# A change to a kernel

A Trainium2 kernel in raw Bass. Each change is traced through the code before it is run; then its result is given, and at the end why.

## The inputs

From the reference program:

~~~python
kernel_name = 'mk_decoder_postln_d2_seqx_r4_3dfd7f'
~~~

The reference program's inputs, by name, type and shape:

~~~text
x: float32 [4, 512, 512]
ctx_2048: float32 [4, 512, 512]
L0_attn_W_in: float32 [512, 1536]
L0_attn_b_in: float32 [1536]
L0_attn_W_out: float32 [512, 512]
L0_attn_b_out: float32 [512]
L0_attn_gamma: float32 [512]
L0_attn_beta: float32 [512]
L0_ffn_gate_w: float32 [512, 64]
L0_ffn_gate_proj_w: float32 [64, 512, 192]
L0_ffn_up_proj_w: float32 [64, 512, 192]
L0_ffn_down_proj_w: float32 [64, 192, 512]
L1_attn_w_qkv: float32 [1536, 512]
L1_attn_b_qkv: float32 [1536]
L1_attn_w_out: float32 [512, 512]
L1_attn_b_out: float32 [512]
L1_xattn_w: float32 [512]
L1_xattn_u: float32 [512]
L1_ffn_gate_weight: float32 [128, 512]
L1_ffn_gate_up_proj: float32 [48, 384, 512]
L1_ffn_down_proj: float32 [48, 512, 192]
L1_ffn_old_to_new: int32 [128]
~~~

## The kernel

This version passes the check below. Parts that the changes do not touch are left out, as marked.

~~~python
from contextlib import ExitStack
import concourse.bass as bass
from concourse import mybir
ALU = mybir.AluOpType
ACT = mybir.ActivationFunctionType
AX = mybir.AxisListType
F32 = mybir.dt.float32
F32R = mybir.dt.float32r
BF16 = mybir.dt.bfloat16
I32 = mybir.dt.int32
U32 = mybir.dt.uint32
P = 128
B, S, D = 4, 512, 512
# ... lines 14 to 51 left out
    def wait(self, n=None):
# ... lines 53 to 78 left out
        self.nc, self.asked, self.there, self.before = nc, asked, there, before
# ... lines 80 to 931 left out
def experts(nc, d, s, which):
# ... lines 933 to 938 left out
    with ctx:
# ... lines 940 to 993 left out
        s_g = s["gathered"][which]
# ... lines 995 to 1048 left out
        def _(pool):
# ... lines 1050 to 1057 left out
            def gather(t):
                nc.gpsimd.indirect_dma_start(
                    out=xg[:, t % G, :], out_offset=None, in_=x,
                    in_offset=bass.IndirectOffsetOnAxis(ap=ids[:, t:t + 1].bitcast(U32), axis=0),
                    bounds_check=TOK + 15, oob_is_err=False).then_inc(s_g[t % G], 16)
# ... lines 1063 to 1085 left out
            for q in range(G):
                pool.wait_ge(s_g[q], n_steps * 16 + (32 if q < LEAD - G else 16))
# ... lines 1088 to 1243 left out
        def _(pe):
# ... lines 1245 to 1278 left out
            def transpose_x(q, g):
                pe.wait_ge(s_g[q], g * 16 + 16)
# ... lines 1281 to 1295 left out
            def down(t, q, r):
                pe.wait_ge(s_hTl, t + 1)
                pe.wait_ge(s_dl, r * 2 + 2)
                pe.wait_ge(s_ye, t + 1)
                n = r % NB
                upper, lower, rest = (w[:, bass.ds(n, 1), :].rearrange("p a n -> p (a n)") for w in (wd_h, wd_l, wd_r))
                nc.tensor.matmul(yp[:, q, :], hT_h[:, q, 0:P], upper, start=True, stop=False)
                nc.tensor.matmul(yp[:, q, :], hT_l[:, q, 0:P], upper, start=False, stop=False)
                nc.tensor.matmul(yp[:, q, :], hT_h[:, q, 0:P], lower, start=False, stop=False)
                nc.tensor.matmul(yp[:, q, :], hT_h[:, q, P:2 * P], rest, start=False, stop=False)
                nc.tensor.matmul(yp[:, q, :], hT_l[:, q, P:2 * P], rest, start=False, stop=True).then_inc(s_y, 1)
            r, _ = ranks(pe, 0, 1)
            transpose_x(0, 0)
            transpose_x(1, 0)
            gate_up(0, 0, r[0])
            transpose_x(2, 0)
            gate_up(1, 1, r[1])
            transpose_h(0, 0)
            with pe.Fori(0, steps) as g:
                with pe.If(g < n_steps):
                    r, _ = ranks(pe, g * G, G + 1)
                    for q in range(G):
                        transpose_x((q + 3) % G, g + (q + 3) // G)
                        gate_up(g * G + q + 2, q % 2, r[q + 2])
                        transpose_h(g * G + q + 1, (q + 1) % 2)
                        down(g * G + q, q % 2, r[q])
def kept_experts(nc, d, s):
    x, acc = d["x5"], (d["acc1"], d["odd1"])
    wgu_d, wd_d = d["wgu1"], d["wd1"]
    ctx = ExitStack()
    with ctx:
        sb, ps, sem = alloc(nc, ctx)
        wgu = sb("wgu_sbk", [P, NF, KC, 2 * INTER])
        wd = sb("wd_sbk", [P, NF, 2, D])
        wgu_h = sb("wgu_hk", [P, NF, KC, 2 * INTER], F32R)
        wgu_l = sb("wgu_lk", [P, NF, KC, 2 * INTER], F32R)
        wd_h = sb("wd_hk", [P, NF, D], F32R)
        wd_l = sb("wd_lk", [P, NF, D], F32R)
        wd_r = sb("wd_rk", [P, NF, D], F32R)
        xg = sb("xgk", [P, GK, D])
        xT_h = sb("xgT_hk", [P, 2, KC, CAP], F32R)
        xT_l = sb("xgT_lk", [P, 2, KC, CAP], F32R)
        sg = sb("sgk", [P, 2, 2, CAP])
        h = sb("hk", [P, 2, 2, CAP])
        h_h = sb("h_hk", [P, 2, 2, CAP], F32R)
        h_l = sb("h_lk", [P, 2, 2, CAP], F32R)
        ysb = sb("ysbk", [P, G, D])
        ids, wts = s["ids"], s["wts"]
        tpx = ps("tpxk", [P, 2, 512])
        gu = ps("guk", [P, 2, 2, 512])
        yp = ps("ypk", [P, 2, 512])
        s_clear = sem("rows_cleared")
        s_wt = [sem(f"expert_loaded{n}") for n in range(2)]
        s_wh = sem("expert_upper")
        s_gl = sem("gate_up_lower")
        s_dl = sem("down_lower")
        s_g = s["gathered"][1]
        s_add = s["added"][1]
        s_xT = sem("x_transposed")
        s_xTh = sem("xT_upper")
        s_xTl = sem("xT_lower")
        s_gu = sem("gate_up_product")
        s_sg = sem("silu_ready")
        s_h = sem("h_ready")
        s_hh = sem("h_upper")
        s_hl = sem("h_lower")
        s_y = sem("down_product")
        s_ye = sem("y_taken")
        block = ctx.enter_context(nc.Block(no_gpsimd_drain=True))
        rounds = T1 // ROUND
        def rows(t):
            return IR if t % 2 else P
        def in_rounds(eng, step):
            step(0, True, False)
            with eng.Fori(1, rounds - 1) as g:
                step(g, False, False)
            step(rounds - 1, False, True)
        @block.sync
        def _(sp):
            for e in range(E1):
# ... lines 1376 to 1381 stand in the diff
                sp.dma_start(wgu[:, n, :, :], wgu_d[e * P:(e + 1) * P, :, :]).then_inc(s_wt[e % 2], 16)
                sp.dma_start(wd[:, n, 0, :], wd_d[e * INTER:e * INTER + P, :]).then_inc(s_wt[e % 2], 16)
                sp.dma_start(wd[0:IR, n, 1, :], wd_d[e * INTER + P:(e + 1) * INTER, :]).then_inc(s_wt[e % 2], 16)
        @block.gpsimd
        def _(pool):
            def gather(t):
                if t >= GK:
                    pool.wait_ge(s_xT, t - GK + 1)
                elif t % 2 == 0:
                    pool.wait_ge(s_clear, t // 2 + 1)
                nc.gpsimd.indirect_dma_start(
                    out=xg[0:rows(t), t % GK, :], out_offset=None, in_=x,
                    in_offset=bass.IndirectOffsetOnAxis(ap=ids[0:rows(t), t:t + 1].bitcast(U32), axis=0),
                    bounds_check=TOK + 15, oob_is_err=False).then_inc(s_g[t // 2 % NF], 16)
            def scatter_add(t):
                if t >= 2:
                    pool.wait_ge(s_add[t % 2], (t // 2) * 16)
                pool.wait_ge(s_ye, t + 3)
                nc.gpsimd.indirect_dma_start(
                    out=acc[t % 2], out_offset=bass.IndirectOffsetOnAxis(ap=ids[0:rows(t), t:t + 1].bitcast(U32), axis=0),
                    in_=ysb[0:rows(t), t % G, :], in_offset=None, bounds_check=TOK + 15, oob_is_err=False,
                    compute_op=ALU.add).then_inc(s_add[t % 2], 16)
            for t in range(GK):
                gather(t)
            for t in range(GK, AHEADK):
                gather(t)
            for t in range(T1):
                scatter_add(t)
                if t + AHEADK < T1:
                    gather(t + AHEADK)
            for n in range(2):
                pool.wait_ge(s_add[n], T1 // 2 * 16)
        @block.scalar
        def _(act):
            act.sem_inc(s_ye, 2)
            def gate_up_upper(g, n, reused):
                act.wait_ge(s_wt[n % 2], (g * (NF // 2) + n // 2) * 48 + 48)
                if reused:
                    act.wait_ge(s_gu, g * ROUND + (2 * n + 2 - ROUND))
                nc.scalar.copy(wgu_h[:, n, :, :], wgu[:, n, :, :]).then_inc(s_wh, 1)
            def down_upper(g, n, reused):
                act.wait_ge(s_wt[n % 2], (g * (NF // 2) + n // 2) * 48 + 48)
                if reused:
                    act.wait_ge(s_y, g * ROUND + (2 * n + 3 - ROUND))
                nc.scalar.copy(wd_h[:, n, :], wd[:, n, 0, :]).then_inc(s_wh, 1)
                nc.scalar.copy(wd_r[0:IR, n, :], wd[0:IR, n, 1, :]).then_inc(s_wh, 1)
            def copy_xT(g, n):
                act.wait_ge(s_xT, g * ROUND + 2 * n + 1)
                nc.scalar.copy(xT_h[:, n % 2, :, 0:P], tpx[:, 0, :].rearrange("p (k m) -> p k m", m=P)).then_inc(s_xTh, 1)
                act.wait_ge(s_xT, g * ROUND + 2 * n + 2)
                nc.scalar.copy(xT_h[:, n % 2, :, P:CAP],
                               tpx[:, 1, :].rearrange("p (k m) -> p k m", m=P)[:, :, 0:IR]).then_inc(s_xTh, 1)
            def silu(g, n):
                act.wait_ge(s_gu, g * ROUND + 2 * n + 1)
                nc.scalar.activation(sg[:, n % 2, 0, :], gu[:, n % 2, 0, 0:CAP], ACT.Silu).then_inc(s_sg, 1)
                act.wait_ge(s_gu, g * ROUND + 2 * n + 2)
                nc.scalar.activation(sg[IR:P, n % 2, 1, :], gu[0:IR, n % 2, 1, 0:CAP], ACT.Silu).then_inc(s_sg, 1)
            def h_upper(g, n):
                act.wait_ge(s_h, g * ROUND + 2 * n + 1)
                nc.scalar.copy(h_h[:, n % 2, 0, :], h[:, n % 2, 0, :]).then_inc(s_hh, 1)
            def rest_upper(g, n):
                act.wait_ge(s_h, g * ROUND + 2 * n + 2)
                nc.scalar.copy(h_h[IR:P, n % 2, 1, :], h[IR:P, n % 2, 1, :]).then_inc(s_hh, 1)
            def weighted(g, q, reused):
                act.wait_ge(s_y, g * ROUND + q + 2)
                if reused:
                    act.wait_ge(s_add[q % 2], g * (8 * ROUND) + (q // 2) * 16 - 16)
                m = IR if q % 2 else P
                nc.scalar.activation(ysb[0:m, q % G, :], yp[0:m, q % 2, :], ACT.Copy,
                                     scale=wts[0:m, bass.ds(g * ROUND + q, 1)]).then_inc(s_ye, 1)
            def step(g, first, last):
                for n in range(NF):
                    if not (last and n + 2 >= NF):
                        copy_xT(g + (n + 2) // NF, (n + 2) % NF)
                    if not (last and n + 3 >= NF):
                        gate_up_upper(g + (n + 3) // NF, (n + 3) % NF, not first or n + 3 >= NF)
                        down_upper(g + (n + 3) // NF, (n + 3) % NF, not first or n + 3 >= NF)
                    if not (last and n + 1 >= NF):
                        silu(g + (n + 1) // NF, (n + 1) % NF)
                        h_upper(g + (n + 1) // NF, (n + 1) % NF)
# ... lines 1462 to 1526 left out
        def _(pe):
            pe.sem_inc(s_y, 1)
            ident = s["ident"]
            def transpose_x(g, n, taken):
                pe.wait_ge(s_g[n], g * 32 + 32)
# ... lines 1532 to 2527 left out
        s.update(ids=sb("idsk", [P, T1], I32), wts=sb("wtsk", [P, T1]))
# ... lines 2529 to 2585 left out
~~~

## The check

Each version is built for the chip and then run in the instruction-level simulator with its race detector on. The run must end, and the outputs must be finite and agree with the reference within bounds. A version can fail by a data race, a semaphore race, a deadlock, NaN or inf, wrong values, a read of memory that it has not written, or a refusal by the build. The simulator fills memory that was never written with NaN and refuses most reads of bytes that still belong to an earlier tile.

## Change 1, to the kernel above

~~~diff
--- before.py
+++ after.py
@@ -1376,6 +1376,9 @@
                 n = e % NF
                 if e >= 2:
                     sp.wait_ge(s_wt[e % 2], e // 2 * 48)
+                if e == 2:
+                    for m in range(2):
+                        sp.wait_ge(s_g[m], 32)
                 if e >= NF:
                     sp.wait_ge(s_gl, e - NF + 1)
                     sp.wait_ge(s_dl, (e - NF) * 2 + 2)
~~~

### Trace

1. The single hunk sits in `sync` of `kept_experts`, inside the Python loop over `e`. At `e == 2` it adds two SP waits, `s_g[0] >= 32` and `s_g[1] >= 32`. They stand after the `s_wt` wait and before expert 2's three loads. No buffer, bank, shape, index or increment changes.

2. Names and range. `s_g = s["gathered"][1]` is bound in the same function, so the SP body can use it. The pool increments `s_g[t // 2 % NF]` and PE waits on `s_g[n]`. Since `gate_up_upper` asks for `(n + 3) // NF`, `NF // 2` and slots `n % NF`, indices 0 and 1 are ordinary slots. `e` and `m` are Python integers and `e` is a separate name from `m`, so `n = e % NF` survives the inner loop. A wait on SP is a legal instruction there; `sp.wait_ge` already stands on the line before.

3. Can the values be reached? `gather(0)` and `gather(1)` each add 16 to `s_g[0]`, giving 32. `gather(2)` and `gather(3)` add 16 each to `s_g[1]`, giving 32. The threshold equals PE's own `pe.wait_ge(s_g[n], g * 32 + 32)` at g = 0, which also fixes the starting value as zero for this function.

4. Can those gathers depend on expert 2's load, closing a cycle? Pool runs `gather(0)`, `gather(1)`, `gather(2)`, `gather(3)` before any scatter, provided the first two loops cover them. For these four gathers, where `t < GK`, the only waits are `s_clear >= 1` at t = 0 and `s_clear >= 2` at t = 2. If GK were as small as 2, t = 2 and 3 would wait for `s_xT >= 1` and `2`, the transposes of expert 0, which need `s_g[0]` and the two halves `tpx[:, 0]`, `tpx[:, 1]`. Expert 2's weights appear in neither path so far as the lines print. The values of GK and AHEADK are left out.

5. Who raises `s_clear`? Its engine's body is left out. The pool waits on it before the first gathers, and its name is `rows_cleared`. For a cycle, the second clear would have to stand behind work on expert 2's weights. No printed line puts it there: the printed scalar lines do not increment `s_clear`, and experts 0 and 1 are still loaded without the new wait. This order is not printed, so it remains a residual doubt.

6. Could the scalar engine block the gathers? A prologue of scalar copies may ask for expert 2 through `s_wt[0] >= 96`, which now comes later. The steady code has `gate_up_upper(g + (n + 3) // NF, ...)`, three ahead. A scalar wait there delays `copy_xT`, but gathers 0 to 3 do not wait on `s_xTh`. PE must in any case see `s_g[1] >= 32` before it transposes expert 1's rows, and expert 1's progress is not a source for these four gathers. The chain is gathers, then SP, then expert 2, then scalar: one direction.

7. Does a wait of 32 mix increments? Two DMAs share one semaphore, and the Trainium skill warns that partial completions of a later DMA may fill an earlier count. Here 32 is the full sum of both, so it means both landed unless a third gather joins early. The next user of `s_g[0]` is t = 2·NF, and of `s_g[1]` t = 2·NF + 2. If GK ≤ 2·NF, `pool.wait_ge(s_xT, t - GK + 1)` needs the transposes of an earlier tile; at t = 2·NF with GK = 2·NF that is tile 0, which PE transposes only after `s_g[0] >= 32`. For t = 2·NF + 2 it is tile 2, after `s_g[1] >= 32`. Should GK be larger, PE's identical threshold would be exposed in the same way; GK is not printed. The increments meeting 32 are then fixed. SP's wait also publishes nothing and reads no gathered byte, so a late SP is harmless: the count only rises.

8. Does the delay upset the loads? Order at `e == 2` is: `s_wt[0] >= 48`, the new waits, then three loads into slot 2 raising `s_wt[0]` to 96. At `e == 3`, `s_wt[1] >= 48`, unchanged. At `e == NF` the `s_gl` and `s_dl` guards still stand. At the last `e`, `e // 2 * 48` is unchanged. Every reader of the weights waits on `s_wt`, directly as in `act.wait_ge(s_wt[n % 2], ...)` or through an engine that did, so lateness costs only time.

9. Weighing. The added waits only strengthen order. The riskiest new access is the `s_g[1] >= 32` wait, closed by `gather(2)` and `gather(3)`, which pool issues before any scatter and which depend only on `s_clear` or early transposes. A deadlock through the unseen clears is the remaining possibility. The forecast is a pass, with somewhat later weight loads.

Verdict before the run: it passes the check (chance of passing: 91 in 100).

### Result

The version passed the check. It also gave the right result on a Trainium2 chip.

## Why change 1 passed

A near version failed with a data race:

~~~text
RaceCondition: Single-core race (core 0)
WRITE(wgu_sbk) without proper synchronization with prior op WRITE(wgu_sbk) that updates expert_loaded1 to 16, but this WRITE only waited on expert_loaded1 >= 0. Both are SDMA packets (numbered per (queue, engine) ring, over the whole run, in the order their producers registered them): prior is packets on HWDGE queue of SP (qSPDynamicHW) engines 0,1,2,3,4,5,6,7,8,9,10,11,12,13,14,15 (#265 on engine 0); current is packets on HWDGE queue of SP (qSPDynamicHW) engines 0,1,2,3,4,5,6,7,8,9,10,11,12,13,14,15 (#268 on engine 0): same ring (engine 0), but no packet from #265 up to (not including) #268 c [cut]
[cut]
~~~

From that version to this one:

~~~diff
--- before.py
+++ after.py
@@ -1378,6 +1378,6 @@
                     sp.wait_ge(s_wt[e % 2], e // 2 * 48)
                 if e == 2:
-                    for n in range(2):
-                        sp.wait_ge(s_g[n], 32)
+                    for m in range(2):
+                        sp.wait_ge(s_g[m], 32)
                 if e >= NF:
                     sp.wait_ge(s_gl, e - NF + 1)
~~~

The easiest place to break was the name of the inner loop's variable. `n = e % NF` is set before the `if e == 2` block and used after it in `wgu[:, n, :, :]`, `wd[:, n, 0, :]` and `wd[0:IR, n, 1, :]`. A Python `for` rebinds its variable in the enclosing scope. `for m in range(2):` leaves `n` alone, so expert 2 keeps its own slot.

The near version wrote `for n in range(2):`, which leaves `n` at 1. Expert 2's loads then aim at slot 1, into which expert 1 has just started loading. The only load wait there, `sp.wait_ge(s_wt[e % 2], e // 2 * 48)`, is `s_wt[0] >= 48`, which covers expert 0. The message agrees: a write of `wgu_sbk` against a prior write that takes `expert_loaded1` to 16, with only `expert_loaded1 >= 0` waited for. Packets #265 and #268 are likely the `wgu` loads of experts 1 and 2, three loads apart.

The deciding rule, Python rebinding, comes from the code. The Trainium skill adds that DMAs on one engine and queue are not ordered in their writes. The waits themselves can be met: gathers 0 to 3 give 32 on each of `s_g[0]` and `s_g[1]`.

The trace in hindsight. The forecast was right. Step 2 decided it with "`n = e % NF` survives the inner loop". Its stated ground, that `e` is a separate name from `m`, is not the operative one: what matters is that `m` differs from `n`. Steps 3 and 4 close the waits with the right counts, 32 from two gathers each.

Step 9 names the `s_g[1]` wait as riskiest; the near version shows the loop name was the riskier place. Step 5 rested on the unprinted raiser of `s_clear`, steps 4 and 7 on the unprinted GK, and step 8's "Every reader of the weights" on unprinted engines. The pass and the chip's right result settle the deadlock doubt for this version.

To carry over. When a change adds a Python loop inside a body that emits instructions, check that its variable does not rebind an index used further down, here the slot `n` of the loads.
